# A change to a kernel

A Trainium2 kernel in Tile for eight cores. Each change is traced through the code before it is run; then its result is given, and at the end why.

## The inputs

From the reference program:

~~~python
kernel_name = 'mk_cond_seq_d2_seqx_r4_b43e31'
~~~

The reference program's inputs, by name, type and shape, before any split over the cores:

~~~text
x: bfloat16 [32, 256, 256]
cond_1024: bfloat16 [32, 256]
L0_cond_w_norm1: bfloat16 [256]
L0_cond_t1_w1: bfloat16 [256, 256]
L0_cond_t1_b1: bfloat16 [256]
L0_cond_t1_w2: bfloat16 [256, 512]
L0_cond_t1_b2: bfloat16 [512]
L0_cond_w_norm2: bfloat16 [256]
L0_cond_t2_w1: bfloat16 [256, 256]
L0_cond_t2_b1: bfloat16 [256]
L0_cond_t2_w2: bfloat16 [256, 512]
L0_cond_t2_b2: bfloat16 [512]
L0_cond_wq: bfloat16 [256, 256]
L0_cond_bq: bfloat16 [256]
L0_cond_wk: bfloat16 [256, 256]
L0_cond_bk: bfloat16 [256]
L0_cond_wv: bfloat16 [256, 256]
L0_cond_bv: bfloat16 [256]
L0_cond_wo: bfloat16 [256, 256]
L0_cond_bo: bfloat16 [256]
L0_cond_w_gate: bfloat16 [256, 1024]
L0_cond_w_up: bfloat16 [256, 1024]
L0_cond_w_down: bfloat16 [1024, 256]
L1_cond_ln_g: bfloat16 [256]
L1_cond_ln_b: bfloat16 [256]
L1_cond_Wg: bfloat16 [256, 256]
L1_cond_bg: bfloat16 [256]
L1_cond_Wb: bfloat16 [256, 256]
L1_cond_bb: bfloat16 [256]
L1_cond_Wqkv: bfloat16 [768, 256]
L1_cond_bqkv: bfloat16 [768]
L1_cond_Wp: bfloat16 [256, 256]
L1_cond_bp: bfloat16 [256]
L1_cond_W1: bfloat16 [1024, 256]
L1_cond_b1: bfloat16 [1024]
L1_cond_W2: bfloat16 [256, 1024]
L1_cond_b2: bfloat16 [256]
~~~

## The kernel

This version passes the check below.

~~~python
import numpy as np
import ml_dtypes
import concourse.bass as bass
import concourse.tile as tile
from concourse import mybir
F32 = mybir.dt.float32
F32R = mybir.dt.float32r
F16 = mybir.dt.float16
BF = mybir.dt.bfloat16
ACTF = mybir.ActivationFunctionType
ALU = mybir.AluOpType
AX = mybir.AxisListType
NB = 4
D = 256
S = 256
EPS = 1e-5
def input_shard_spec():
    mesh = ("core_a", "core_b", "hbm")
    return {"x": (mesh, None, None), "cond_1024": (mesh, None)}
def _tables():
    inv = 1.0 / (10000.0 ** (np.arange(0, 16, 2, dtype=np.float32) / 16.0))
    t = np.arange(S, dtype=np.float32)
    f = np.outer(inv.astype(np.float32), t).astype(np.float32)
    cos, sin = np.cos(f), np.sin(f)
    cos16 = np.concatenate([cos, cos], 0)
    sin16 = np.concatenate([sin, -sin], 0)
    rope = np.stack([np.tile(cos16, (8, 1)), np.tile(sin16, (8, 1))], 1)
    p = np.arange(128)
    odd = (p % 32) // 16
    mask = np.zeros((128, 4), np.float32)
    mask[:, 0] = odd == 0
    mask[:, 1] = odd == 1
    mask[:, 2] = (p % 32 == 16) | (p % 32 == 17)
    mask[:, 3] = (p % 32 == 0) | (p % 32 == 1)
    ident = np.eye(128, dtype=np.float32)
    swap = ident[(p // 16) * 16 + (p % 16 + 8) % 16]
    mats = np.stack([ident] + [m * (odd == e)[None, :] for e in range(2) for m in (ident, swap)], 1)
    return rope.astype(np.float32), mask, mats
def kernel(tc: tile.TileContext, ins: dict, outs: list) -> None:
    nc = tc.nc
    rope_np, mask_np, mats_np = _tables()
    rope_d = nc.inline_tensor(np.ascontiguousarray(rope_np), name="rope_tab")
    mask_d = nc.inline_tensor(np.ascontiguousarray(mask_np), name="mask_tab")
    mats_d = nc.inline_tensor(np.ascontiguousarray(mats_np).astype(ml_dtypes.bfloat16), name="mats_tab")
    import contextlib
    with contextlib.ExitStack() as es:
        cp = es.enter_context(tc.sbuf_pool(name="const", bufs=1))
        wk_ = es.enter_context(tc.sbuf_pool(name="work", bufs=2))
        w12 = es.enter_context(tc.sbuf_pool(name="work12", bufs=12))
        w3 = es.enter_context(tc.sbuf_pool(name="work3", bufs=3))
        w4 = es.enter_context(tc.sbuf_pool(name="work4", bufs=4))
        w1b = es.enter_context(tc.sbuf_pool(name="work1", bufs=1))
        pg = es.enter_context(tc.psum_pool(name="pg", bufs=3))
        po = es.enter_context(tc.psum_pool(name="po", bufs=1))
        ps1 = es.enter_context(tc.psum_pool(name="ps1", bufs=2))
        ps2 = es.enter_context(tc.psum_pool(name="ps2", bufs=2))
        def const(shape, dt, name):
            return cp.tile(shape, dt, name=name)
        def g(shape, dt, name):
            return pg.tile(shape, dt, name=name, tag="g")
        V, A, P, T = nc.vector, nc.scalar, nc.gpsimd, nc.tensor
        warm = const([128, 512], BF, "warm")
        V.memset(warm[:], 0.0)
        def wtile(name, kc, n):
            return const([128, kc, n], BF, name)
        def wload(t, name, eng):
            eng.dma_start(out=t[:], in_=ins[name][:, :].rearrange("(c p) o -> p c o", p=128))
        xs = const([128, 2 * NB, D], BF, "xs")
        mats = const([128, 5, 128], BF, "mats")
        ident = mats[:, 0, :]
        mask = const([128, 4], F32, "mask")
        rope = const([128, 2, S], F32, "rope")
        w1 = [wtile(f"w1_{n}", 2, 256) for n in range(2)]
        w2 = [wtile(f"w2_{n}", 2, 512) for n in range(2)]
        wq, wk, wv, wo = (wtile(n, 2, 256) for n in ("wq", "wk", "wv", "wo"))
        wg, wu = (wtile(n, 2, 1024) for n in ("wg", "wu"))
        wd = wtile("wd", 8, 256)
        wgn, wbn, wpn = (wtile(n, 2, 256) for n in ("wgn", "wbn", "wpn"))
        wqkv = const([128, 2, 3, D], BF, "wqkv")
        bqkv = const([128, 2, 3], BF, "bqkv")
        R0 = const([10, D], BF, "R0")
        R1 = const([11, D], BF, "R1")
        def xload(eng, b):
            eng.dma_start(out=xs[:, 2 * b:2 * b + 2, :], in_=ins["x"][b].rearrange("(q p) d -> p q d", p=128))
        def rload(eng, R, k, name, n=1):
            eng.dma_start(out=R[k:k + n, :], in_=ins[name][:].rearrange("(k d) -> k d", k=n))
        nc.sync.dma_start(out=R0[0:4, :], in_=ins["cond_1024"][:, :])
        rload(nc.scalar, R0, 4, "L0_cond_t1_b1")
        nc.gpsimd.dma_start(out=mats[:], in_=mats_d[:, :, :])
        wload(w1[0], "L0_cond_t1_w1", nc.sync)
        xload(nc.scalar, 0)
        rload(nc.gpsimd, R0, 5, "L0_cond_t1_b2", 2)
        rload(nc.scalar, R0, 7, "L0_cond_w_norm1")
        rload(nc.gpsimd, R0, 8, "L0_cond_bq")
        rload(nc.gpsimd, R0, 9, "L0_cond_bk")
        wload(wq, "L0_cond_wq", nc.sync)
        wload(w2[0], "L0_cond_t1_w2", nc.sync)
        wload(wk, "L0_cond_wk", nc.scalar)
        nc.gpsimd.dma_start(out=mask[:], in_=mask_d[:, :])
        nc.scalar.dma_start(out=rope[:], in_=rope_d[:, :, :])
        wload(wv, "L0_cond_wv", nc.sync)
        for b in range(1, NB):
            xload(nc.sync, b)
        R1ROWS = {}
        k = 0
        for nm, n in (("L0_cond_t2_b1", 1), ("L0_cond_t2_b2", 2), ("L0_cond_w_norm2", 1), ("L0_cond_bv", 1), ("L0_cond_bo", 1),
                      ("L1_cond_ln_g", 1), ("L1_cond_ln_b", 1), ("L1_cond_bg", 1), ("L1_cond_bb", 1), ("L1_cond_bp", 1)):
            R1ROWS[nm[8:]] = k
            rload(nc.gpsimd, R1, k, nm, n)
            k += n
        wload(wo, "L0_cond_wo", nc.sync)
        wload(w1[1], "L0_cond_t2_w1", nc.sync)
        wload(w2[1], "L0_cond_t2_w2", nc.sync)
        wload(wg, "L0_cond_w_gate", nc.sync)
        wload(wu, "L0_cond_w_up", nc.sync)
        wload(wd, "L0_cond_w_down", nc.sync)
        nc.sync.dma_start(out=wqkv[:], in_=ins["L1_cond_Wqkv"][:, :].rearrange("(c p j) i -> p c j i", p=128, j=3))
        wload(wgn, "L1_cond_Wg", nc.sync)
        wload(wbn, "L1_cond_Wb", nc.sync)
        wload(wpn, "L1_cond_Wp", nc.sync)
        nc.gpsimd.dma_start(out=bqkv[:], in_=ins["L1_cond_bqkv"][:].rearrange("(c p j) -> p c j", p=128, j=3))
        nhalf = const([128, 2], F32, "nhalf")
        V.memset(nhalf[:], -0.5)
        def rstd(out, var):
            V.tensor_scalar(out=out, in0=var, scalar1=EPS, scalar2=None, op0=ALU.add)
            P.tensor_tensor(out=out, in0=out, in1=nhalf[:, 0:1], op=ALU.pow)
        ones = const([1, 128], BF, "ones")
        V.memset(ones[:], 1.0)
        msts = []
        for i in range(2):
            m = const([128, 2, 4, 64], BF, f"mst{i}")
            P.memset(m[:], 0.0)
            msts.append(m)
        vxs = []
        for i in range(NB):
            vx = const([128, 2, 16, 18], F16, f"vx{i}")
            P.memset(vx[:], 1.0)
            vxs.append(vx)
        ident16 = const([128, 128], F16, "ident16")
        matr = const([128, 5, 128], F32R, "matr")
        identr = matr[:, 0, :]
        RT0 = const([128, 2, 10], BF, "RT0")
        RT1 = const([128, 2, 11], BF, "RT1")
        def cols(R, RT, n):
            pr = g([128, 2, 12], BF, "pr")
            for c in range(2):
                T.transpose(pr[:, c, 0:n], R[:, 128 * c:128 * c + 128], ident[0:n, 0:n])
            V.tensor_copy(out=RT[:], in_=pr[:, :, 0:n])
        cols(R0, RT0, 10)
        cT = RT0[:, :, 0:4]
        b1 = [RT0[:, :, 4], None]
        b2 = [RT0[:, :, 5:7], None]
        wn = [RT0[:, :, 7], None]
        bq, bk = RT0[:, :, 8], RT0[:, :, 9]
        def r1c(nm):
            return RT1[:, :, R1ROWS[nm]]
        def to_r(src, nm, eng, perm=False):
            t = const([128, 2, 256], F32R, nm)
            if not perm:
                if eng is A:
                    A.copy(out=t[:], in_=src[:])
                else:
                    eng.tensor_copy(out=t[:], in_=src[:])
            else:
                o = t[:].rearrange("p c (h t e) -> p (c h) t e", t=2, e=8)
                s_ = src[:].rearrange("p c (h t e) -> p (c h) t e", t=2, e=8)
                for k in range(2):
                    eng.tensor_copy(out=o[:, :, k, :], in_=s_[:, :, 1 - k, :])
            return t
        r1 = const([128, 8], F32, "r1")
        sq = const([128, 8], F32, "sq")
        dhi = const([128, 8, 128], BF, "dhi")
        dlo = const([128, 8, 128], BF, "dlo")
        def stat0(b):
            stat0a(b)
            stat0b(b)
        def stat0a(b):
            t0 = 2 * b
            for t in (t0, t0 + 1):
                junk = wk_.tile([128, D], F32, name="junk")
                A.activation(junk[:], xs[:, t, :], ACTF.Square, accum_out=sq[:, t:t + 1])
            V.tensor_scalar(out=r1[:, t0:t0 + 2], in0=sq[:, t0:t0 + 2], scalar1=1.0 / D, scalar2=EPS, op0=ALU.mult, op1=ALU.add)
            P.tensor_tensor(out=r1[:, t0:t0 + 2], in0=r1[:, t0:t0 + 2], in1=nhalf[:, 0:2], op=ALU.pow)
        def stat0b(b):
            for t in (2 * b, 2 * b + 1):
                V.tensor_scalar(out=dhi[:, t, :], in0=ident, scalar1=r1[:, t:t + 1], scalar2=None, op0=ALU.mult)
                V.scalar_tensor_tensor(out=dlo[:, t, :], in0=ident, scalar=r1[:, t:t + 1], in1=dhi[:, t, :], op0=ALU.mult, op1=ALU.subtract)
        stat0(0)
        V.tensor_copy(out=matr[:], in_=mats[:])
        wq_r = to_r(wq, "wq_r", A)
        wk_r = to_r(wk, "wk_r", A)
        wv_r = to_r(wv, "wv_r", A)
        bcol = const([128, 2, 2], F32, "bcol")
        for i, bb_ in enumerate((bq, bk)):
            V.tensor_copy(out=bcol[:, i, :], in_=bb_)
        ada = []
        def cond0(n):
            z = g([128, 2, NB], F32, f"z{n}")
            for oc in range(2):
                for kc in range(2):
                    T.matmul(z[:, oc, :], w1[n][:, kc, 128 * oc:128 * oc + 128], cT[:, kc, :], start=kc == 0, stop=kc == 1)
            z2 = const([128, 2, NB], F32, f"z2{n}")
            V.tensor_tensor(out=z2[:], in0=z[:], in1=b1[n].unsqueeze(2).to_broadcast([128, 2, NB]), op=ALU.add)
            th = const([128, 2, NB], F32, f"th{n}")
            A.activation(th[:], z2[:], ACTF.Tanh, scale=0.5)
            yield
            h2 = const([128, 2, NB], F32, f"h2{n}")
            V.scalar_tensor_tensor(out=h2[:], in0=th[:], scalar=1.0, in1=z2[:], op0=ALU.add, op1=ALU.mult)
            hh = const([128, 2, 2, NB], BF, f"hh{n}")
            h3 = const([128, 2, NB], F32, f"h3{n}")
            V.tensor_copy(out=hh[:, :, 0, :], in_=h2[:])
            V.tensor_tensor(out=h3[:], in0=h2[:], in1=hh[:, :, 0, :], op=ALU.subtract)
            V.tensor_copy(out=hh[:, :, 1, :], in_=h3[:])
            yield
            ss = g([128, 4, NB], F32, f"ss{n}")
            for oc in range(4):
                for j, (kc, hl) in enumerate([(0, 0), (0, 1), (1, 0), (1, 1)]):
                    T.matmul(ss[:, oc, :], w2[n][:, kc, 128 * oc:128 * oc + 128], hh[:, kc, hl, :], start=j == 0, stop=j == 3)
            sb = const([128, 4, NB], F32, f"sb{n}")
            for k in range(2):
                V.scalar_tensor_tensor(out=sb[:, 2 * k:2 * k + 2, :], in0=ss[:, 2 * k:2 * k + 2, :], scalar=0.5, in1=b2[n][:, :, k].unsqueeze(2).to_broadcast([128, 2, NB]), op0=ALU.mult, op1=ALU.add)
            a = const([128, 2, NB], F32, f"a{n}")
            V.scalar_tensor_tensor(out=a[:], in0=sb[:, 0:2, :], scalar=1.0, in1=wn[n].unsqueeze(2).to_broadcast([128, 2, NB]), op0=ALU.add, op1=ALU.mult)
            ada.append((a, sb))
            yield
        for _ in cond0(0):
            pass
        def fold_row(bias_cols, w, brow, nm):
            pr = g([1, D], F32, nm + "p")
            T.matmul(pr[:], bias_cols[:, 0:1], w[:, 0, :], start=True, stop=False)
            T.matmul(pr[:], bias_cols[:, 1:2], w[:, 1, :], start=False, stop=False)
            T.matmul(pr[:], ident[0:11, brow:brow + 1], R1[:], start=False, stop=True)
            row = const([1, D], F16, nm)
            V.tensor_copy(out=row[:], in_=pr[:])
            return row
        rows_ = {}
        def prep_l0():
            cols(R1, RT1, 11)
            b1[1] = r1c("t2_b1")
            k = R1ROWS["t2_b2"]
            b2[1] = RT1[:, :, k:k + 2]
            wn[1] = r1c("w_norm2")
            P.tensor_copy(out=ident16[:], in_=ident)
            yield
            yield from cond0(1)
            rows_[0] = fold_row(r1c("bv"), wo, R1ROWS["bo"], "row0")
            yield
        L1 = {}
        def prep_l1():
            def tr(src_fn, nm, eng, scale=None):
                dst = const([128, 2, 256], BF, nm)
                pt = g([128, 2, 256], BF, nm + "p")
                for kc in range(2):
                    for oc in range(2):
                        T.transpose(pt[:, kc, 128 * oc:128 * oc + 128], src_fn(oc)[:, 128 * kc:128 * kc + 128], ident)
                if scale is not None:
                    V.tensor_scalar(out=dst[:], in0=pt[:], scalar1=scale, scalar2=None, op0=ALU.mult)
                elif eng is A:
                    A.copy(out=dst[:], in_=pt[:])
                else:
                    V.tensor_copy(out=dst[:], in_=pt[:])
                return dst
            for j, nm in enumerate(("wqT", "wkT", "wvT")):
                L1[nm] = tr(lambda oc, j=j: wqkv[:, oc, j, :], nm, A)
                yield
            L1["wpT"] = tr(lambda oc: wpn[:, oc, :], "wpT", V, 1.0 / 16.0)
            yield
            wgT = tr(lambda oc: wgn[:, oc, :], "wgT", A)
            yield
            wbT = tr(lambda oc: wbn[:, oc, :], "wbT", A)
            yield
            gp = g([128, 2, 2, NB], F32, "gp")
            for i, w in enumerate((wgT, wbT)):
                for oc in range(2):
                    for kc in range(2):
                        T.matmul(gp[:, i, oc, :], w[:, kc, 128 * oc:128 * oc + 128], cT[:, kc, :], start=kc == 0, stop=kc == 1)
            def bc(nm):
                return r1c(nm).unsqueeze(2).to_broadcast([128, 2, NB])
            gb = const([128, 2, 2, NB], F32, "gb")
            V.tensor_tensor(out=gb[:, 0], in0=gp[:, 0], in1=bc("bg"), op=ALU.add)
            V.tensor_tensor(out=gb[:, 1], in0=gp[:, 1], in1=bc("bb"), op=ALU.add)
            Ac = const([128, 2, NB], F32, "Ac")
            Bc = const([128, 2, NB], F32, "Bc")
            V.tensor_tensor(out=Ac[:], in0=gb[:, 0], in1=bc("ln_g"), op=ALU.mult)
            V.tensor_tensor(out=Bc[:], in0=gb[:, 0], in1=bc("ln_b"), op=ALU.mult)
            V.tensor_tensor(out=Bc[:], in0=Bc[:], in1=gb[:, 1], op=ALU.add)
            L1["A"], L1["B"] = Ac, Bc
            yield
            def sel(nm):
                k = R1ROWS[nm]
                return ident[0:11, k:k + 1].to_broadcast([11, 128])
            lnp = g([128, 2, D], F32, "lnp")
            for i, nm in enumerate(("ln_g", "ln_b")):
                T.matmul(lnp[:, i, :], sel(nm), R1[:], start=True, stop=True)
            lnb = const([128, 2, D], F32, "lnb")
            A.copy(out=lnb[:], in_=lnp[:])
            At = const([128, NB, D], F32, "At")
            Bt = const([128, NB, D], F32, "Bt")
            L1["At"], L1["Bt"] = At, Bt
            for b in range(NB):
                pb = g([128, 2, D], F32, "pb")
                for i, (w, nm) in enumerate(((wgT, "bg"), (wbT, "bb"))):
                    for kc in range(2):
                        T.matmul(pb[:, i, :], cT[:, kc, b:b + 1].to_broadcast([128, 128]), w[:, kc, :], start=kc == 0, stop=False)
                    T.matmul(pb[:, i, :], sel(nm), R1[:], start=False, stop=True)
                gbt = wk_.tile([128, 2, D], F32, name="gbt")
                A.copy(out=gbt[:], in_=pb[:])
                P.tensor_tensor(out=At[:, b, :], in0=gbt[:, 0, :], in1=lnb[:, 0, :], op=ALU.mult)
                P.tensor_tensor(out=Bt[:, b, :], in0=gbt[:, 0, :], in1=lnb[:, 1, :], op=ALU.mult)
                P.tensor_tensor(out=Bt[:, b, :], in0=gbt[:, 1, :], in1=Bt[:, b, :], op=ALU.add)
                yield
            L1["row"] = fold_row(bqkv[:, :, 2], L1["wpT"], R1ROWS["bp"], "row1")
            qb = const([128, 2, 2], F32, "qb")
            for i in range(2):
                V.tensor_copy(out=qb[:, i, :], in_=bqkv[:, :, i])
            L1["qb"] = qb
            yield
        WARM = 0
        st8 = {}
        def s1_pair(l, b, c, qt, rp):
            u = st8[l, b]
            if ("negm", c) not in u:
                u["negm", c] = wk_.tile([128, 2, 4, 2], F32, name="negm")
            mms, fins = [], []
            for r in (2 * rp, 2 * rp + 1):
                s1 = ps1.tile([128, 2, S], F32, name="s1")
                for _ in range(WARM):
                    T.matmul(s1[:].rearrange("p a b -> p (a b)"), warm[:, 0:128], warm[:], start=True, stop=True)
                mms.append([lambda r=r, f=f, s1=s1: T.matmul(s1[:, f, :], u["qm"][32 * r:32 * r + 32, c, 1 - f, 128 * qt:128 * qt + 128],
                                                            u["ka"][32 * r:32 * r + 32, c, 1 - f, :], start=True, stop=True) for f in range(2)])
                fins.append(lambda r=r, s1=s1: V.tensor_reduce(out=u["negm", c][:, qt, r, :], in_=s1[:], axis=AX.X, op=ALU.max, negate=True))
            return mms, fins
        def mx_split(l, b, c):
            u = st8[l, b]
            mst, negm = msts[c], u["negm", c]
            V.tensor_copy(out=mst[:, :, :, 0:34:33], in_=negm[:])
            V.tensor_tensor(out=mst[:, :, :, 2:36:33], in0=negm[:], in1=mst[:, :, :, 0:34:33], op=ALU.subtract)
        def mx_qa(l, b, c):
            u = st8[l, b]
            mst = msts[c]
            mT = g([128, 2, S], F32, "mT")
            idq = identr if l == 0 else ident
            for e in range(2):
                T.matmul(mT[:, e, :], idq, u["qm"][:, c, e, :], start=True, stop=False)
                for qt in range(2):
                    T.matmul(mT[:, e, 128 * qt:128 * qt + 128], mst[:, qt, :, :].rearrange("p r (k f) -> p f (r k)", f=2)[:, 1 - e, :],
                             ident, start=False, stop=qt == 1)
            qa = wk_.tile([128, 2, S], F32R if l == 0 else BF, name=f"qa{l}")
            A.copy(out=qa[:], in_=mT[:])
            u["qa", c] = qa
        def s2_pair(l, b, c, kc, rp):
            u = st8[l, b]
            qa = u["qa", c]
            mms, fins = [], []
            for r in (2 * rp, 2 * rp + 1):
                s2 = ps2.tile([128, 2, S], F32, name="s2")
                mms.append([lambda r=r, e=e, s2=s2: T.matmul(s2[:, e, :], u["ka"][32 * r:32 * r + 32, c, e, 128 * kc:128 * kc + 128],
                                                            qa[32 * r:32 * r + 32, e, :], start=True, stop=True) for e in range(2)])
                def fin(r=r, s2=s2):
                    pt = w12.tile([128, 2, S], F16, name="pt")
                    A.activation(pt[:], s2[:], ACTF.Exp, scale=0.25 if l == 0 else 1.0)
                    u["pt", r, kc] = pt
                fins.append(fin)
            return mms, fins
        def pv_pair(l, b, c, rp):
            u = st8[l, b]
            if rp == 0:
                u["O"] = po.tile([128, 2, 8, 18], F32, name="O")
            O = u["O"]
            for r in (2 * rp, 2 * rp + 1):
                for e in range(2):
                    h = 2 * r + e
                    for qt in range(2):
                        for kc in range(2):
                            T.matmul(O[:, qt, h, 0:17], u["pt", r, kc][:, e, 128 * qt:128 * qt + 128],
                                     u["vx"][:, kc, 8 * c + h, 0:17], start=kc == 0, stop=kc == 1)
            if rp == 1:
                if c == 0:
                    u["at"] = wk_.tile([128, 2, D], F16, name="at")
                rz = wk_.tile([128, 2, 8], F32, name="rz")
                V.reciprocal(out=rz[:], in_=O[:, :, :, 16])
                V.tensor_tensor(out=u["at"][:, :, 128 * c:128 * c + 128].rearrange("p q (h d) -> p q h d", d=16),
                                in0=O[:, :, :, 0:16], in1=rz[:].unsqueeze(3).to_broadcast([128, 2, 8, 16]), op=ALU.mult)
        def attn_T(l, b):
            at = st8[l, b]["at"]
            aT = wk_.tile([128, 2, S], F16, name="aT")
            pT = g([128, 2, S], F16, "pT")
            for fc in range(2):
                for qt in range(2):
                    T.transpose(pT[:, fc, 128 * qt:128 * qt + 128], at[:, qt, 128 * fc:128 * fc + 128], ident16[:])
            A.copy(out=aT[:], in_=pT[:])
            st8[l, b]["aT"] = aT
        x1 = const([128, 8, D], F32, "x1")
        def out_proj(aT, w, row):
            wp = g([128, 2, D], F32, "wp")
            for qt in range(2):
                for kc in range(2):
                    T.matmul(wp[:, qt, :], aT[:, kc, 128 * qt:128 * qt + 128], w[:, kc, :], start=kc == 0, stop=False)
                T.matmul(wp[:, qt, :], ones[:], row[:], start=False, stop=True)
            return wp
        def l0_pre(b):
            a, sb = ada[0]
            px = g([128, 2, S], F32, "px")
            for fc in range(2):
                for qt in range(2):
                    t = 2 * b + qt
                    T.matmul(px[:, fc, 128 * qt:128 * qt + 128], xs[:, t, 128 * fc:128 * fc + 128], dhi[:, t, :], start=True, stop=False)
                    T.matmul(px[:, fc, 128 * qt:128 * qt + 128], xs[:, t, 128 * fc:128 * fc + 128], dlo[:, t, :], start=False, stop=True)
            nx = wk_.tile([128, 2, S], F32R, name="nx")
            for fc in range(2):
                A.activation(nx[:, fc, :], px[:, fc, :], ACTF.Identity, scale=a[:, fc, b:b + 1], bias=sb[:, 2 + fc, b:b + 1])
            yield
            tts = []
            for i, w in enumerate((wq_r, wk_r)):
                pq = g([128, 2, S], F32, "pq")
                for oc in range(2):
                    for kc in range(2):
                        T.matmul(pq[:, oc, :], w[:, kc, 128 * oc:128 * oc + 128], nx[:, kc, :], start=kc == 0, stop=kc == 1)
                tt = wk_.tile([128, 2, 2, S], F32R, name="tt")
                for j in range(2):
                    for oc in range(2):
                        V.scalar_tensor_tensor(out=tt[:, j, oc, :], in0=pq[:, oc, :], scalar=bcol[:, i, oc:oc + 1], in1=rope[:, j, :], op0=ALU.add, op1=ALU.mult)
                tts.append(tt)
                yield
            qk = []
            for i in range(2):
                m = (w3 if i else wk_).tile([128, 2, 2, S], F32R, name=f"qkm{i}")
                for e in range(2):
                    pm = g([128, 2, S], F32, "pm")
                    for j in range(2):
                        T.matmul(pm[:], matr[:, 1 + 2 * e + j, :], tts[i][:, j, :, :], start=j == 0, stop=j == 1)
                    if i == 0:
                        A.copy(out=m[:, :, e, :], in_=pm[:])
                    else:
                        A.activation(m[:, :, e, :], pm[:], ACTF.Identity, bias=mask[:, 2 + e:3 + e])
                qk.append(m)
                yield
            pv = g([128, 2, D], F32, "pv")
            for qt in range(2):
                for kc in range(2):
                    T.matmul(pv[:, qt, :], nx[:, kc, 128 * qt:128 * qt + 128], wv_r[:, kc, :], start=kc == 0, stop=kc == 1)
            vx = vxs[b]
            A.copy(out=vx[:, :, :, 0:16], in_=pv[:].rearrange("p q (h d) -> p q h d", d=16))
            st8[0, b] = dict(qm=qk[0], ka=qk[1], vx=vx)
            yield
        def l0_post(b):
            attn_T(0, b)
            yield
            aT = st8[0, b]["aT"]
            wp = g([128, 2, D], F32, "wp")
            for qt in range(2):
                T.matmul(wp[:, qt, :], ident, xs[:, 2 * b + qt, :], start=True, stop=False)
                for kc in range(2):
                    T.matmul(wp[:, qt, :], aT[:, kc, 128 * qt:128 * qt + 128], wo[:, kc, :], start=False, stop=False)
                T.matmul(wp[:, qt, :], ones[:], rows_[0][:], start=False, stop=True)
            A.copy(out=x1[:, 2 * b:2 * b + 2, :], in_=wp[:])
            sq2 = wk_.tile([128, 2], F32, name="sq2")
            for qt in range(2):
                junk = wk_.tile([128, D], F32, name="junk")
                A.activation(junk[:], x1[:, 2 * b + qt, :], ACTF.Square, accum_out=sq2[:, qt:qt + 1])
            P.tensor_scalar(out=sq2[:], in0=sq2[:], scalar1=1.0 / D, scalar2=EPS, op0=ALU.mult, op1=ALU.add)
            P.tensor_tensor(out=sq2[:], in0=sq2[:], in1=nhalf[:], op=ALU.pow)
            xn = wk_.tile([128, 2, D], F16, name="xn2")
            for qt in range(2):
                P.tensor_scalar(out=xn[:, qt, :], in0=x1[:, 2 * b + qt, :], scalar1=sq2[:, qt:qt + 1], scalar2=None, op0=ALU.mult)
            st8[0, b]["xn"] = xn
            yield
        def transposed(xn, dst, off, a, s_):
            pT = g([128, 2, S], F16, "pT")
            for fc in range(2):
                for qt in range(2):
                    T.transpose(pT[:, fc, 128 * qt:128 * qt + 128], xn[:, qt, 128 * fc:128 * fc + 128], ident16[:])
            for fc in range(2):
                A.activation(dst[:, fc, off:off + 256], pT[:, fc, :], ACTF.Identity, scale=a[fc], bias=s_[fc])
        def ffn(b):
            a, sb = ada[1]
            n2 = wk_.tile([128, 2, S], F16, name="n2")
            transposed(st8[0, b]["xn"], n2, 0, [a[:, fc, b:b + 1] for fc in range(2)], [sb[:, 2 + fc, b:b + 1] for fc in range(2)])
            yield "gelu"
            gu = wk_.tile([128, 8, S], BF, name="gu")
            gts = []
            for f in range(0, 8, 2):
                pgt = g([128, 2, S], F32, "pgt")
                for k in range(2):
                    for kc in range(2):
                        T.matmul(pgt[:, k, :], wg[:, kc, 128 * (f + k):128 * (f + k) + 128], n2[:, kc, :], start=kc == 0, stop=kc == 1)
                gt = w4.tile([128, 2, S], F16, name="gt")
                A.activation(gt[:], pgt[:], ACTF.Gelu)
                gts.append(gt)
            yield
            for f in range(0, 8, 2):
                pu = g([128, 2, S], F32, "pu")
                for k in range(2):
                    for kc in range(2):
                        T.matmul(pu[:, k, :], wu[:, kc, 128 * (f + k):128 * (f + k) + 128], n2[:, kc, :], start=kc == 0, stop=kc == 1)
                V.tensor_tensor(out=gu[:, f:f + 2, :], in0=pu[:], in1=gts[f // 2][:], op=ALU.mult)
                if f % 4 == 2:
                    yield
            pd = g([128, 2, D], F32, "pd")
            for qt in range(2):
                for f in range(8):
                    T.matmul(pd[:, qt, :], gu[:, f, 128 * qt:128 * qt + 128], wd[:, f, :], start=f == 0, stop=f == 7)
            V.tensor_tensor(out=x1[:, 2 * b:2 * b + 2, :], in0=pd[:], in1=x1[:, 2 * b:2 * b + 2, :], op=ALU.add)
            yield
        def ln_stats(src, t):
            mv = wk_.tile([128, 2, 2], F32, name="mv")
            for qt in range(2):
                st = wk_.tile([128, 6], F32, name="st")
                V.bn_stats(out=st[:], in_=src[:, t + qt, :])
                V.bn_aggr(out=mv[:, qt, :], in_=st[:])
            P.tensor_scalar(out=mv[:, :, 1], in0=mv[:, :, 1], scalar1=EPS, scalar2=None, op0=ALU.add)
            P.tensor_tensor(out=mv[:, :, 1], in0=mv[:, :, 1], in1=nhalf[:], op=ALU.pow)
            return mv
        def l1_pre(b):
            xn = wk_.tile([128, 2, D], F16, name="xn")
            mv = ln_stats(x1, 2 * b)
            for qt in range(2):
                P.tensor_scalar(out=xn[:, qt, :], in0=x1[:, 2 * b + qt, :], scalar1=mv[:, qt, 0:1], scalar2=mv[:, qt, 1:2], op0=ALU.subtract, op1=ALU.mult)
            yield
            yield
            hT = wk_.tile([128, 2, S], F16, name="hT")
            transposed(xn, hT, 0, [L1["A"][:, fc, b:b + 1] for fc in range(2)], [L1["B"][:, fc, b:b + 1] for fc in range(2)])
            yield
            fulls = []
            for i, w in enumerate((L1["wqT"], L1["wkT"])):
                pq = g([128, 2, S], F32, "pq")
                for oc in range(2):
                    for kc in range(2):
                        T.matmul(pq[:, oc, :], w[:, kc, 128 * oc:128 * oc + 128], hT[:, kc, :], start=kc == 0, stop=kc == 1)
                full = wk_.tile([128, 2, S], BF, name=f"qkf{i}")
                for oc in range(2):
                    A.activation(full[:, oc, :], pq[:, oc, :], ACTF.Identity, bias=L1["qb"][:, i, oc:oc + 1])
                fulls.append(full)
            yield
            pv = g([128, 2, D], F32, "pv")
            for qt in range(2):
                for kc in range(2):
                    T.matmul(pv[:, qt, :], hT[:, kc, 128 * qt:128 * qt + 128], L1["wvT"][:, kc, :], start=kc == 0, stop=kc == 1)
            vx = vxs[b]
            A.copy(out=vx[:, :, :, 0:16], in_=pv[:].rearrange("p q (h d) -> p q h d", d=16))
            qk = []
            for i in range(2):
                m = (w3 if i else wk_).tile([128, 2, 2, S], BF, name=f"qkb{i}")
                for e in range(2):
                    if i == 0:
                        V.tensor_scalar(out=m[:, :, e, :], in0=fulls[i][:], scalar1=mask[:, e:e + 1], scalar2=None, op0=ALU.mult)
                    else:
                        V.tensor_scalar(out=m[:, :, e, :], in0=fulls[i][:], scalar1=mask[:, e:e + 1], scalar2=mask[:, 2 + e:3 + e], op0=ALU.mult, op1=ALU.add)
                qk.append(m)
            st8[1, b] = dict(qm=qk[0], ka=qk[1], vx=vx)
            yield
        def l1_post(b):
            last = b == NB - 1
            attn_T(1, b)
            yield
            wp = out_proj(st8[1, b]["aT"], L1["wpT"], L1["row"])
            h1 = wk_.tile([128, 2, D], F32, name="h1")
            V.tensor_tensor(out=h1[:], in0=wp[:], in1=x1[:, 2 * b:2 * b + 2, :], op=ALU.add)
            yield
            mine = wk_.tile([128, 2, D], BF, name="mine")
            mv = ln_stats(h1, 0)
            for qt in range(2):
                u = wk_.tile([128, D], F32, name="u")
                w_ = wk_.tile([128, D], F32, name="w_")
                P.tensor_tensor(out=u[:], in0=h1[:, qt, :], in1=L1["Bt"][:, b, :], op=ALU.add)
                if last:
                    V.scalar_tensor_tensor(out=w_[:], in0=h1[:, qt, :], scalar=mv[:, qt, 0:1], in1=L1["At"][:, b, :], op0=ALU.subtract, op1=ALU.mult)
                    V.scalar_tensor_tensor(out=mine[:, qt, :], in0=w_[:], scalar=mv[:, qt, 1:2], in1=u[:], op0=ALU.mult, op1=ALU.add)
                else:
                    P.tensor_scalar(out=w_[:], in0=h1[:, qt, :], scalar1=mv[:, qt, 0:1], scalar2=mv[:, qt, 1:2], op0=ALU.subtract, op1=ALU.mult)
                    P.tensor_tensor(out=w_[:], in0=w_[:], in1=L1["At"][:, b, :], op=ALU.mult)
                    P.tensor_tensor(out=mine[:, qt, :], in0=w_[:], in1=u[:], op=ALU.add)
            ev = w1b.tile([128, 8, 2 * D], BF, name="every")
            with tc.collective(replica_groups=[list(range(8))], shared_outs=[ev[:]], sems=1) as cc:
                (recv,) = cc.sems
                inc = cc.remote_dma_broadcast_einops(ev[:], mine[:].rearrange("p q d -> p (q d)"), remote_sem=recv, repeat="R p f -> S p R f")
                cc.wait_inc(recv, inc, acquire=[ev[:]])
            ov = outs[0][:, :, :].rearrange("(r b) (q p) d -> b q p r d", b=NB, p=128)
            for qt in range(2):
                nc.sync.dma_start(out=ov[b, qt], in_=ev[:, :, D * qt:D * qt + D])
            yield
        def late_stats():
            for b in range(1, NB):
                stat0a(b)
                yield
                stat0b(b)
        units = [(l, b, c) for l in range(2) for b in range(NB) for c in range(2)]
        fill = [
            ("st", 0, None, late_stats), ("pl0", 1, None, prep_l0), ("pre01", 2, None, lambda: l0_pre(1)), ("pl1", 6, None, prep_l1),
            ("pre02", 10, None, lambda: l0_pre(2)), ("pre03", 18, None, lambda: l0_pre(3)),
        ]
        for b in range(NB):
            fill.append((f"post0{b}", 0, 2 * b + 2, lambda b=b: l0_post(b)))
            fill.append((f"ffn{b}", 0, f"post0{b}", lambda b=b: ffn(b)))
            fill.append((f"pre1{b}", 8 * b + 24, f"ffn{b}", lambda b=b: l1_pre(b)))
            if b < NB - 1:
                fill.append((f"post1{b}", 0, 2 * b + 10, lambda b=b: l1_post(b)))
        ready = {"post0": 3, "ffn": 0, "pre": 0}
        for _ in l0_pre(0):
            pass
        LAG = 6
        N = len(units) * 4
        def main():
            live, started, over = [], set(), {}
            h = 0
            pvq = []
            pv_done = 0
            qa_next = 0
            split_done = 0
            left = []
            gs = 0
            gelu_at = -9
            busy = False
            while h < N or pvq or live:
                for f in fill:
                    nm, st, need, fn = f
                    if nm in started or gs < st:
                        continue
                    if isinstance(need, int) and pv_done < need:
                        continue
                    if isinstance(need, str) and (need not in over or gs < over[need] + (2 if need[:4] == "post" else 1)):
                        continue
                    if nm[:3] == "ffn" and busy:
                        continue
                    started.add(nm)
                    if nm[:3] == "ffn":
                        busy = True
                    live.append([nm, fn()])
                u1 = gs // 4
                if gs < N and gs % 8 == 0 and gs:
                    nm = f"pre{units[u1][0]}{units[u1][1]}"
                    while nm not in over:
                        assert nm in started, nm
                        f = [f for f in live if f[0] == nm][0]
                        for _ in f[1]:
                            pass
                        live.remove(f)
                        over[nm] = gs
                n2 = 0
                if gs != gelu_at and h < N and h // 4 < qa_next and (gs >= N or h // 4 <= u1 - 1):
                    n2 = 1
                    if gs - LAG > h and gs % 2 and (h + 1) // 4 < qa_next:
                        n2 = 2
                sec = []
                for k in range(n2):
                    if h < N:
                        j = h % 4
                        sec.append(s2_pair(*units[h // 4], j // 2, j % 2))
                        if j >= 2:
                            pvq.append((gs + 1, h // 4, j - 2))
                        last_rp = j % 2
                        h += 1
                fst = None
                if gs < N:
                    if gs % 4 == 0:
                        left = [(0, 0), (0, 1), (1, 0), (1, 1)]
                    pick = next((x for x in left if sec and x[1] != (h - len(sec)) % 2), left[0])
                    left.remove(pick)
                    fst = s1_pair(*units[u1], *pick)
                both = ([fst] if fst else []) + sec[:1]
                for k in range(2):
                    for mms, _ in both:
                        for m in mms:
                            m[k]()
                for mms, _ in sec[1:]:
                    for k in range(2):
                        for m in mms:
                            m[k]()
                for _, fins in both + sec[1:]:
                    for fn in fins:
                        fn()
                if gs < N and gs % 4 == 3:
                    mx_split(*units[u1])
                    split_done = u1 + 1
                elif qa_next < split_done and qa_next <= h // 4 + 1:
                    mx_qa(*units[qa_next])
                    qa_next += 1
                while pvq and pvq[0][0] <= gs:
                    _, u, rp = pvq.pop(0)
                    pv_pair(*units[u], rp)
                    if rp == 1:
                        pv_done = u + 1
                for f in list(live):
                    try:
                        if next(f[1]) == "gelu":
                            gelu_at = gs + 1
                    except StopIteration:
                        live.remove(f)
                        over[f[0]] = gs
                        if f[0][:3] == "ffn":
                            busy = False
                gs += 1
            assert len(started) == len(fill)
        with tc.manual_schedule(engines={mybir.EngineType.PE, mybir.EngineType.Activation, mybir.EngineType.DVE}):
            main()
            for _ in l1_post(3):
                pass
~~~

## The check

Each version is built for the chip and then run in the instruction-level simulator with its race detector on. The run must end, and the outputs must be finite and agree with the reference within bounds. A version can fail by a data race, a semaphore race, a deadlock, NaN or inf, wrong values, a read of memory that it has not written, or a refusal by the build. The simulator fills memory that was never written with NaN and refuses most reads of bytes that still belong to an earlier tile. Tile gives a tile its slot at its first write; tiles of one tag take their slots in the order in which the code first writes them, while other ready work may be reordered; a deadlock over slots is found when the kernel is built.

## Change 1, to the kernel above

~~~diff
--- before.py
+++ after.py
@@ -91,8 +91,8 @@
         xload(nc.scalar, 0)
         rload(nc.gpsimd, R0, 5, "L0_cond_t1_b2", 2)
         rload(nc.scalar, R0, 7, "L0_cond_w_norm1")
-        rload(nc.gpsimd, R0, 8, "L0_cond_bq")
-        rload(nc.gpsimd, R0, 9, "L0_cond_bk")
+        rload(nc.scalar, R0, 8, "L0_cond_bq")
+        rload(nc.scalar, R0, 9, "L0_cond_bk")
         wload(wq, "L0_cond_wq", nc.sync)
         wload(w2[0], "L0_cond_t1_w2", nc.sync)
         wload(wk, "L0_cond_wk", nc.scalar)
@@ -101,14 +101,14 @@
         wload(wv, "L0_cond_wv", nc.sync)
         for b in range(1, NB):
             xload(nc.sync, b)
+        wload(wo, "L0_cond_wo", nc.sync)
         R1ROWS = {}
         k = 0
         for nm, n in (("L0_cond_t2_b1", 1), ("L0_cond_t2_b2", 2), ("L0_cond_w_norm2", 1), ("L0_cond_bv", 1), ("L0_cond_bo", 1),
                       ("L1_cond_ln_g", 1), ("L1_cond_ln_b", 1), ("L1_cond_bg", 1), ("L1_cond_bb", 1), ("L1_cond_bp", 1)):
             R1ROWS[nm[8:]] = k
-            rload(nc.gpsimd, R1, k, nm, n)
+            rload(nc.sync, R1, k, nm, n)
             k += n
-        wload(wo, "L0_cond_wo", nc.sync)
         wload(w1[1], "L0_cond_t2_w1", nc.sync)
         wload(w2[1], "L0_cond_t2_w2", nc.sync)
         wload(wg, "L0_cond_w_gate", nc.sync)
@@ -127,14 +127,14 @@
         ones = const([1, 128], BF, "ones")
         V.memset(ones[:], 1.0)
         msts = []
-        for i in range(2):
+        for i in range(3):
             m = const([128, 2, 4, 64], BF, f"mst{i}")
-            P.memset(m[:], 0.0)
+            V.memset(m[:], 0.0)
             msts.append(m)
         vxs = []
         for i in range(NB):
             vx = const([128, 2, 16, 18], F16, f"vx{i}")
-            P.memset(vx[:], 1.0)
+            V.memset(vx[:], 1.0)
             vxs.append(vx)
         ident16 = const([128, 128], F16, "ident16")
         matr = const([128, 5, 128], F32R, "matr")
@@ -332,12 +332,12 @@
             return mms, fins
         def mx_split(l, b, c):
             u = st8[l, b]
-            mst, negm = msts[c], u["negm", c]
+            mst, negm = msts[(8 * l + 2 * b + c) % 3], u["negm", c]
             V.tensor_copy(out=mst[:, :, :, 0:34:33], in_=negm[:])
             V.tensor_tensor(out=mst[:, :, :, 2:36:33], in0=negm[:], in1=mst[:, :, :, 0:34:33], op=ALU.subtract)
         def mx_qa(l, b, c):
             u = st8[l, b]
-            mst = msts[c]
+            mst = msts[(8 * l + 2 * b + c) % 3]
             mT = g([128, 2, S], F32, "mT")
             idq = identr if l == 0 else ident
             for e in range(2):
@@ -359,7 +359,7 @@
                 def fin(r=r, s2=s2):
                     pt = w12.tile([128, 2, S], F16, name="pt")
                     A.activation(pt[:], s2[:], ACTF.Exp, scale=0.25 if l == 0 else 1.0)
-                    u["pt", r, kc] = pt
+                    u["pt", c, r, kc] = pt
                 fins.append(fin)
             return mms, fins
         def pv_pair(l, b, c, rp):
@@ -372,7 +372,7 @@
                     h = 2 * r + e
                     for qt in range(2):
                         for kc in range(2):
-                            T.matmul(O[:, qt, h, 0:17], u["pt", r, kc][:, e, 128 * qt:128 * qt + 128],
+                            T.matmul(O[:, qt, h, 0:17], u["pt", c, r, kc][:, e, 128 * qt:128 * qt + 128],
                                      u["vx"][:, kc, 8 * c + h, 0:17], start=kc == 0, stop=kc == 1)
             if rp == 1:
                 if c == 0:
@@ -410,30 +410,32 @@
             for fc in range(2):
                 A.activation(nx[:, fc, :], px[:, fc, :], ACTF.Identity, scale=a[:, fc, b:b + 1], bias=sb[:, 2 + fc, b:b + 1])
             yield
+            qk = [(w3 if i else wk_).tile([128, 2, 2, S], F32R, name=f"qkm{i}") for i in range(2)]
             tts = []
-            for i, w in enumerate((wq_r, wk_r)):
+            for oc in range(2):
                 pq = g([128, 2, S], F32, "pq")
-                for oc in range(2):
+                tt = wk_.tile([128, 2, 2, S], F32R, name="tt")
+                for i, w in enumerate((wq_r, wk_r)):
                     for kc in range(2):
-                        T.matmul(pq[:, oc, :], w[:, kc, 128 * oc:128 * oc + 128], nx[:, kc, :], start=kc == 0, stop=kc == 1)
-                tt = wk_.tile([128, 2, 2, S], F32R, name="tt")
-                for j in range(2):
-                    for oc in range(2):
-                        V.scalar_tensor_tensor(out=tt[:, j, oc, :], in0=pq[:, oc, :], scalar=bcol[:, i, oc:oc + 1], in1=rope[:, j, :], op0=ALU.add, op1=ALU.mult)
+                        T.matmul(pq[:, i, :], w[:, kc, 128 * oc:128 * oc + 128], nx[:, kc, :], start=kc == 0, stop=kc == 1)
+                    for j in range(2):
+                        V.scalar_tensor_tensor(out=tt[:, i, j, :], in0=pq[:, i, :], scalar=bcol[:, i, oc:oc + 1], in1=rope[:, j, :], op0=ALU.add, op1=ALU.mult)
                 tts.append(tt)
                 yield
-            qk = []
-            for i in range(2):
-                m = (w3 if i else wk_).tile([128, 2, 2, S], F32R, name=f"qkm{i}")
-                for e in range(2):
+            for oc in range(2):
+                for i in range(2):
                     pm = g([128, 2, S], F32, "pm")
-                    for j in range(2):
-                        T.matmul(pm[:], matr[:, 1 + 2 * e + j, :], tts[i][:, j, :, :], start=j == 0, stop=j == 1)
+                    for e in range(2):
+                        for j in range(2):
+                            T.matmul(pm[:, e, :], matr[:, 1 + 2 * e + j, :], tts[oc][:, i, j, :], start=j == 0, stop=j == 1)
                     if i == 0:
-                        A.copy(out=m[:, :, e, :], in_=pm[:])
+                        A.copy(out=qk[i][:, oc, :, :], in_=pm[:])
+                    elif b == 0:
+                        A.activation(qk[i][:, oc, 0, :], pm[:, 0, :], ACTF.Identity, bias=mask[:, 2:3])
+                        V.tensor_scalar(out=qk[i][:, oc, 1, :], in0=pm[:, 1, :], scalar1=mask[:, 3:4], scalar2=None, op0=ALU.add)
                     else:
-                        A.activation(m[:, :, e, :], pm[:], ACTF.Identity, bias=mask[:, 2 + e:3 + e])
-                qk.append(m)
+                        for e in range(2):
+                            A.activation(qk[i][:, oc, e, :], pm[:, e, :], ACTF.Identity, bias=mask[:, 2 + e:3 + e])
                 yield
             pv = g([128, 2, D], F32, "pv")
             for qt in range(2):
@@ -487,6 +489,8 @@
                 gt = w4.tile([128, 2, S], F16, name="gt")
                 A.activation(gt[:], pgt[:], ACTF.Gelu)
                 gts.append(gt)
+                if f == 2:
+                    yield "gelu"
             yield
             for f in range(0, 8, 2):
                 pu = g([128, 2, S], F32, "pu")
@@ -570,7 +574,7 @@
                     P.tensor_scalar(out=w_[:], in0=h1[:, qt, :], scalar1=mv[:, qt, 0:1], scalar2=mv[:, qt, 1:2], op0=ALU.subtract, op1=ALU.mult)
                     P.tensor_tensor(out=w_[:], in0=w_[:], in1=L1["At"][:, b, :], op=ALU.mult)
                     P.tensor_tensor(out=mine[:, qt, :], in0=w_[:], in1=u[:], op=ALU.add)
-            ev = w1b.tile([128, 8, 2 * D], BF, name="every")
+            ev = wk_.tile([128, 8, 2 * D], BF, name="every")
             with tc.collective(replica_groups=[list(range(8))], shared_outs=[ev[:]], sems=1) as cc:
                 (recv,) = cc.sems
                 inc = cc.remote_dma_broadcast_einops(ev[:], mine[:].rearrange("p q d -> p (q d)"), remote_sem=recv, repeat="R p f -> S p R f")
@@ -637,7 +641,7 @@
                         live.remove(f)
                         over[nm] = gs
                 n2 = 0
-                if gs != gelu_at and h < N and h // 4 < qa_next and (gs >= N or h // 4 <= u1 - 1):
+                if gs != gelu_at and h < N and h // 4 < qa_next and (gs >= N or gs - LAG >= h):
                     n2 = 1
                     if gs - LAG > h and gs % 2 and (h + 1) // 4 < qa_next:
                         n2 = 2
@@ -672,6 +676,7 @@
                 if gs < N and gs % 4 == 3:
                     mx_split(*units[u1])
                     split_done = u1 + 1
+                    assert qa_next > u1 - 3
                 elif qa_next < split_done and qa_next <= h // 4 + 1:
                     mx_qa(*units[qa_next])
                     qa_next += 1
~~~

### Trace

1. The diff, in order.
- `bq`/`bk` loads move to `nc.scalar`; R1 row loads move to `nc.sync`, after `wo`. Same R0/R1 rows.
- `msts` grows to 3, and its memsets and those of `vxs` move to VectorE.
- `mx_split`/`mx_qa` index `msts` by unit number mod 3.
- The `pt` dictionary key gains `c`.
- `l0_pre` loops over `oc` first: `pq`, `tt`, `pm` are relaid, and for b = 0 VectorE writes half of `qkm1`.
- `ffn` gains a second `yield "gelu"`.
- `every` moves from 1 buffer to `wk_` (2).
- The s2 gate becomes `gs - LAG >= h`, and an assert on `qa_next` is added.

2. Loads. R0 is [10, D]; rows 0-3, 4, 5-6, 7, 8, 9 are still all written before `cols(R0, RT0, 10)`. R1 rows: 1+2+1+1+1+1+1+1+1+1 = 11, all written. `wo` and R1 are separate tiles, so moving one past the other touches no shared bytes.

3. Memsets. mst is BF and vx is F16, both in SBUF, which VectorE may write. `range(3)` covers index 2, and zero is written over the whole tile before the first split. Only columns 0, 33, 2, 35 of 64 are later rewritten, the same ones for every unit, so stale values from unit k-3 are fully replaced.

4. `l0_pre` layout. `tt[:, i, j, :]` holds (pq_i + bias) times rope j for one `oc`. `pm[:, e, :]` sums `matr[:, 1 + 2 * e + j, :]` over `tts[oc][:, i, j, :]`, landing in `qk[i][:, oc, e, :]`. Formerly `m[:, :, e, :]` with `oc` in dimension 1: the same element. `bcol[:, i, oc:oc + 1]` is unchanged. For b = 0, e = 1 gets `mask[:, 3:4]` by add, equal to bias `mask[:, 2 + e:3 + e]`.

5. PSUM in that code. `pm` is 2·256·4 = 2048 bytes, one bank; the pools take 3+1+2+2 = 8 banks. Does e = 1's start damage e = 0? The Trainium skill states first_mm clears bits, not data, across the bank; the e = 0 group has already had its j = 1 matmul, so nothing accumulates there again. In `pq`, VectorE reads half 0 while TensorE goes on to half 1 of the same bank, and in `pm` ScalarE and VectorE both read one bank. Each pair belongs to one tile, and Tile serializes two engines on one bank of a tensor. The VectorE operand set is one PSUM tensor plus an SBUF pointer, which is legal.

6. Schedule by hand, since PE, ACT and DVE keep code order.
- gs 3 splits unit 0; gs 4 does qa0.
- gs 6 is the first s2 (6-6 >= 0), so h = gs-5 afterwards: gs 8 h=3 and qa1; gs 13 h=8; gs 16 h=11 and qa3.
- pv_done = 2 at gs 14; post00 runs 15-16 and is over at 17; ffn0 starts at 19.
- gelu skips at 20 and 21 leave h=14; then 22→15, 23→17, 24→18, 25→20, caught up.
- ffn1 starts at 29, skips 30, 31; ffn2 at 36, skips 37, 38; ffn3 at 45, skips 46, 47. Each recovers through odd double steps.

7. Does the extra yield break `assert nm in started`? ffn0 is over at 25, pre10 starts 26, deadline 32. ffn1 is over at 35, pre11 starts 36, deadline 40. ffn2 is over at 42, pre12 starts 43, deadline 48. ffn3 is over at 51, pre13 starts 52, deadline 56. All have started; unfinished ones are drained there.

8. The new assert at gs%4 == 3: at gs 23, qa_next is 5 against u1-3 = 2; at gs 47, qa10 ran at 44, so 11 > 8. It holds, and it also shows `mst` of unit k-3 has been read in emission order before unit k's split.

9. Slots against code order.
- `qkm1` (3): the fourth first write is pre03 at gs 21; it needs s2 of units 0 and 1, h = 8, emitted at gs 13.
- `qkm0` (2): pre02 writes at 13, after qa1 at 8; pre03 at 21, after qa3 at 16.
- `qkb0`: pre12 at 47 against qa9 at 40; pre13 at 56 against qa11 at 48. `qkb1`: pre13 at 56 against h = 40 at gs 45.
- qa (2): the gate `qa_next <= h // 4 + 1` means unit k-2's s2 is emitted already.
- Each of these first writes comes in code order after the readers it waits on, so no cycle appears among them.

10. `pt`, 12 slots. The worst case is j = 2 and 3 in one odd step: 8 live. The following even step can add only one pair, 10 live, before pv runs. j = 1,2 then j = 3: also 8. With `c` in the key, the next unit's j = 0 no longer replaces a name that pv still needs; writer and reader both use `("pt", c, r, kc)`. Tail: gs 64 gives h = 59, qa15 passes as 15 <= 14+1, and h reaches 64 at gs 69.

11. `every` with two slots: the broadcast for b = 2 reuses b = 0's slot. The release covers the two output DMAs from `ev`, and `shared_outs=[ev[:]]` hands the slot to the collective, whose ready signals hold peers. Every core makes the same allocation. `wait_inc(recv, inc, acquire=[ev[:]])` precedes the output DMA.

12. Space, in bytes per partition with tiles padded to 32.
- Const: loads and weights 38208; nhalf to RT1 (mst 3072, vx 4608, matr 2560, others) 10912, giving 49120; to_r, stats, dhi/dlo, bcol 10336, giving 59456; cond0 512 and rows 1024, giving 60992; prep_l1 16544, giving 77536; x1 8192, giving 85728.
- `wk_`: 36064 plus every 8192 = 44256, twice is 88512.
- w12 12288, w3 18432, w4 4096, w1b 0.
- Total 209056 against about 208 KiB: about 3,800 bytes spare. The skill gives 208 KiB as approximate, so this margin is the thinnest in the change.

13. Weighing. Layout, names, slot order, asserts and banks all close. The riskiest new access is the second `every` slot, closed for bytes by the sum in step 12 and for peers by `shared_outs=[ev[:]]` with the `wait_inc` acquire. A pass is expected; a space refusal is the residual risk.

Verdict before the run: it passes the check (chance of passing: 84 in 100).

### Result

The version passed the check.

## Why change 1 passed

A near version produced NaN or inf:

~~~text
concourse.bass_interp.WorkerFailure: Worker process crashed during simulation: 1 (exit code 1), 2 (exit code 1), 3 (exit code 1), 4 (exit code 1), 5 (exit code 1), 6 (exit code 1), 7 (exit code 1), 8 (exit code 1)
Worker 1 raised bass_rust.NonfiniteError: rz_1929 has 4048 nonfinite elements, 12.353515625%
(The other workers' errors are in this exception's `raised`, and on stderr.)
~~~

From that version to this one:

~~~diff
--- before.py
+++ after.py
@@ -128,5 +128,5 @@
         V.memset(ones[:], 1.0)
         msts = []
-        for i in range(2):
+        for i in range(3):
             m = const([128, 2, 4, 64], BF, f"mst{i}")
             V.memset(m[:], 0.0)
@@ -333,10 +333,10 @@
         def mx_split(l, b, c):
             u = st8[l, b]
-            mst, negm = msts[c], u["negm", c]
+            mst, negm = msts[(8 * l + 2 * b + c) % 3], u["negm", c]
             V.tensor_copy(out=mst[:, :, :, 0:34:33], in_=negm[:])
             V.tensor_tensor(out=mst[:, :, :, 2:36:33], in0=negm[:], in1=mst[:, :, :, 0:34:33], op=ALU.subtract)
         def mx_qa(l, b, c):
             u = st8[l, b]
-            mst = msts[c]
+            mst = msts[(8 * l + 2 * b + c) % 3]
             mT = g([128, 2, S], F32, "mT")
             idq = identr if l == 0 else ident
@@ -360,5 +360,5 @@
                     pt = w12.tile([128, 2, S], F16, name="pt")
                     A.activation(pt[:], s2[:], ACTF.Exp, scale=0.25 if l == 0 else 1.0)
-                    u["pt", r, kc] = pt
+                    u["pt", c, r, kc] = pt
                 fins.append(fin)
             return mms, fins
@@ -373,5 +373,5 @@
                     for qt in range(2):
                         for kc in range(2):
-                            T.matmul(O[:, qt, h, 0:17], u["pt", r, kc][:, e, 128 * qt:128 * qt + 128],
+                            T.matmul(O[:, qt, h, 0:17], u["pt", c, r, kc][:, e, 128 * qt:128 * qt + 128],
                                      u["vx"][:, kc, 8 * c + h, 0:17], start=kc == 0, stop=kc == 1)
             if rp == 1:
@@ -642,5 +642,5 @@
                         over[nm] = gs
                 n2 = 0
-                if gs != gelu_at and h < N and h // 4 < qa_next and (gs >= N or h // 4 <= u1 - 1):
+                if gs != gelu_at and h < N and h // 4 < qa_next and (gs >= N or gs - LAG >= h):
                     n2 = 1
                     if gs - LAG > h and gs % 2 and (h + 1) // 4 < qa_next:
@@ -677,4 +677,5 @@
                     mx_split(*units[u1])
                     split_done = u1 + 1
+                    assert qa_next > u1 - 3
                 elif qa_next < split_done and qa_next <= h // 4 + 1:
                     mx_qa(*units[qa_next])
~~~

The weakest place is the order inside one trip of `main()`: the s2 pairs are emitted before the trip's `pv_pair` calls, and both head groups of a batch share `st8[l, b]`. By hand, gs 25 issues indices 18 and 19 (unit 4, j = 2, 3), with `pv_pair` due at gs 26. At gs 26 index 20, unit 5 with j = 0, stores new `pt` tiles first. `u["pt", c, r, kc]` keeps unit 4's.

The near version's `u["pt", r, kc]` does not. Its gate and second gelu pause lead to indices 26 and 27 (unit 6) at gs 33 and index 28 (unit 7) at gs 34, so unit 6's rp 0 product mixes kc 0 from unit 7 with kc 1 from unit 6.

The message fits: 12.353515625% of rz's 2048 elements is 253, about a quarter of the 1024 that rp 0 supplies, as when both units' row maxima lie in the dropped halves. Likely those F16 exponentials underflow to 0 and `V.reciprocal` gives inf. 4048 is 16·253, matching the 16-wide broadcast read.

The rule comes from the code: a Python name binds the last tile stored. The original kernel has one pause per ffn; its doubled steps at gs 29, 37 and 45 end units 5, 7 and 9, after which another batch's dictionary is used.

On a chip. No chip run of this version is shown, and a pass in the simulator leaves that open.

The trace in hindsight. The forecast was right. Step 10 decided it: "the next unit's j = 0 no longer replaces a name that pv still needs", which is the near version's fault; it gave no trip, though step 6's "24→18, 25→20" puts the case at gs 26. Step 13 ranked the `every` slot and the space margin above it. Step 12's 209056 recounts, and the result settles that it fits. Step 11's "whose ready signals hold peers" rests on builder behaviour not printed; `wait_inc` itself only declares a count that this core's accesses to `ev` then wait for. The third `mst` does not decide the near run: through unit 7, its qa u is emitted at gs 4u+4, before split u+2 at gs 4u+11.

To carry over. When a change shifts the trips in which a software pipeline issues its stages, check each dictionary key shared by successive units: run the doubled steps by hand and see whether a later unit rebinds a name before the earlier unit's consumer is emitted.
